# A change to a kernel

A Trainium2 kernel in raw Bass. Each change is traced through the code before it is run; then its result is given, and at the end why.

## The inputs

From the reference program:

~~~python
kernel_name = 'mk_xattn_ffn_d4_seqx_r8_470f25'
~~~

The reference program's inputs, by name, type and shape:

~~~text
x: float32 [4, 512, 128]
ctx_1024: float32 [4, 77, 128]
mask_Bx1xSxS2_ik0: int32 [4, 1, 512, 77]
mask_Bx1xS2_bk0: bool [4, 1, 77]
mask_BxSxS2_ik1: int32 [4, 512, 77]
L0_xattn_Wq: float32 [16, 128, 8]
L0_xattn_Wk: float32 [16, 128, 8]
L0_xattn_Wv: float32 [16, 128, 8]
L0_xattn_out_w: float32 [128, 128]
L0_xattn_out_b: float32 [128]
L0_xattn_coupling: float32 [16]
L0_ffn_fast_b: float32 [16, 16]
L0_ffn_w_fc: float32 [512, 128]
L0_ffn_w_proj: float32 [128, 512]
L0_ffn_u: float32 [512, 16]
L0_ffn_v: float32 [16, 128]
L0_ffn_gate: float32 []
L1_xattn_Wq: float32 [1024, 128]
L1_xattn_Wk: float32 [1024, 128]
L1_xattn_Wv: float32 [1024, 128]
L1_xattn_Wo: float32 [128, 1024]
L1_xattn_bo: float32 [128]
L1_ffn_We: float32 [8, 128, 128]
L1_ffn_be: float32 [8, 128]
L1_ffn_Wg: float32 [128, 8]
L1_ffn_bg: float32 [8]
L2_xattn_Wq: float32 [128, 128]
L2_xattn_Wk: float32 [128, 128]
L2_xattn_Wv: float32 [128, 128]
L2_xattn_Wp: float32 [128, 128]
L2_xattn_bp: float32 [128]
L2_ffn_ln_g: float32 [128]
L2_ffn_ln_b: float32 [128]
L2_ffn_attn_w: float32 [128, 128]
L2_ffn_attn_b: float32 [128]
L2_ffn_gate_w: float32 [128, 8]
L2_ffn_w1: float32 [8, 128, 512]
L2_ffn_b1: float32 [8, 512]
L2_ffn_w2: float32 [8, 512, 128]
L2_ffn_b2: float32 [8, 128]
L2_ffn_next_w: float32 [128, 128]
L2_ffn_next_b: float32 [128]
L3_xattn_wq: float32 [128, 128]
L3_xattn_wk: float32 [128, 128]
L3_xattn_wv: float32 [128, 128]
L3_xattn_w_out: float32 [128, 128]
L3_ffn_attn_nw: float32 [128]
L3_ffn_attn_nb: float32 [128]
L3_ffn_wg: float32 [128, 8]
L3_ffn_inter_w: float32 [8, 128, 512]
L3_ffn_inter_b: float32 [8, 512]
L3_ffn_output_w: float32 [8, 512, 128]
L3_ffn_output_b: float32 [8, 128]
L3_ffn_res_inter_w: float32 [128, 512]
L3_ffn_res_inter_b: float32 [512]
L3_ffn_res_output_w: float32 [512, 128]
L3_ffn_res_output_b: float32 [128]
L3_ffn_res_coef: float32 [128, 2]
~~~

## The kernel

This version passes the check below. Parts that the changes do not touch are left out, as marked.

~~~python
import math
from contextlib import ExitStack
import numpy as np
import concourse.bass as bass
from concourse import mybir
F32 = mybir.dt.float32
BF16 = mybir.dt.bfloat16
I32 = mybir.dt.int32
U32 = mybir.dt.uint32
U8 = mybir.dt.uint8
ALU = mybir.AluOpType
ACT = mybir.ActivationFunctionType
AX = mybir.AxisListType
P = 128
NB = 4
NT = 4
NTOK = NB * NT * P
CK = 77
# ... lines 19 to 27 left out
H16 = 16
BANK_HEADS = [(0, 6), (6, 12), (12, 16)]
ROWS16 = H16 * CK
CHUNKS16 = [(s, min(P, ROWS16 - s)) for s in range(0, ROWS16, P)]
CHUNKS2 = [(0, CK), (CK, CK)]
def head_pieces(chunks):
# ... lines 34 to 39 stand in the diff
    def __init__(self, nc, ctx, name, credit=0):
        self.sem = ctx.enter_context(nc.semaphore(name))
        self.credit = credit
        self.total = credit
        self.base = {}
    def plan(self, phase, per, reps=1):
        self.base[phase] = (self.total, per)
        self.total += per * reps
    def after(self, phase, j=0, b=0):
        base, per = self.base[phase]
        return b * per + (base + j + 1)
class Bank:
    def __init__(self, nc, ctx, name):
        self.t = ctx.enter_context(nc.psum_tensor(name, [P, 512], F32))
        self.full = Event(nc, ctx, name + "_full")
        self.drained = Event(nc, ctx, name + "_drained", credit=1)
    def plan(self, phase, per, reps=1):
        self.full.plan(phase, per, reps)
        self.drained.plan(phase, per, reps)
    def wait_empty(self, pe, phase, j=0, b=0):
        pe.wait_ge(self.drained.sem, self.drained.after(phase, j - 1, b))
    def wait_full(self, eng, phase, j=0, b=0):
        eng.wait_ge(self.full.sem, self.full.after(phase, j, b))
    def wait_drained(self, eng, phase, j=0, b=0):
        eng.wait_ge(self.drained.sem, self.drained.after(phase, j, b))
def spread(ap, axis, n):
    v = ap.unsqueeze(axis)
    shape = list(v.shape)
    shape[axis] = n
    return v.broadcast_to(shape)
STOP = 8
def four_layers(nc, a, out):
    ctx = ExitStack()
    with ctx:
        def sb(name, shape, dt=F32):
            return ctx.enter_context(nc.sbuf_tensor(name, shape, dt))
        def event(name, credit=0):
            return Event(nc, ctx, name, credit)
        S = [Bank(nc, ctx, f"scores{i}") for i in range(3)]
        TB = [Bank(nc, ctx, f"probsT{i}") for i in range(2)]
        O = Bank(nc, ctx, "mixed")
        X = Bank(nc, ctx, "transposed")
        Y = Bank(nc, ctx, "result")
# ... lines 83 to 95 left out
        probT = sb("probT", [P, 10 * P])
        mx = sb("mx", [P, 2, H16])
        rden = sb("rden", [P, 2, H16])
        mix = sb("mix", [P, NT, P])
        mixT = sb("mixT", [P, NT * P])
        hT = sb("hT", [P, NC, 512])
        ident = sb("ident", [P, P])
# ... lines 103 to 109 stand in the diff
        keysT = ctxT[:, :, PAD:PAD + CK]
# ... lines 111 to 117 stand in the diff
        mask3 = sb("mask3", [P, NB * NT, CK], BF16)
        mask_raw = sb("mask_raw", [P, NB * NT, CK], I32)
        src_raw = sb("src_raw", [P, NB, CK], U8)
        src_bias = sb("src_bias", [P, NB, CK], BF16)
        causal = sb("causal", [P, CK])
        w0 = sb("w0", [P, 4, P])
        w3 = sb("w3", [P, 4, P])
        w2 = sb("w2", [P, 4, P])
        wT = sb("wT", [P, 3, P])
        out_wT = sb("out_wT", [P, 2, P])
        rows = sb("rows", [1, 6, P])
        head_bias = sb("head_bias", [P, H16])
# ... lines 130 to 155 left out
        ph = sb("ph", [H16, 24])
        phw = sb("phw", [H16, H16 + 2])
        dg = sb("dg", [H16, H16])
        ones16 = sb("ones16", [H16, P])
# ... lines 160 to 187 left out
        res_w1 = w0[:, :, :].rearrange("p c d -> p (c d)")
# ... lines 189 to 196 left out
        w1oT = big[:, 1, 0:1024].rearrange("p (c d) -> p c d", c=8)
        head_mat = big[:, 1, 1024:3072].rearrange("p (q c d) -> p q c d", q=2, c=8)
        loaded = {}
# ... lines 200 to 205 stand in the diff
        pool_passed = event("pool_passed")
        mv_ready = event("mv_ready")
        ve_ready = event("ve_ready")
# ... lines 209 to 216 left out
        dve_prep = event("dve_prep")
# ... lines 218 to 240 left out
        loads = {n: 0 for n in loaded}
        def load(eng, group, dst, src, **kw):
            loads[group] += 16
            eng.dma_start(dst, src, **kw).then_inc(loaded[group].sem, 16)
# ... lines 245 to 281 left out
        def ln_stats_dve(dve, L, b, j=0):
            if j == 0:
                p = prev_of(L, b)
                if p is None:
                    dve.wait_ge(loaded["x"].sem, 16)
# ... lines 287 to 294 left out
            dve.sem_inc(passed.sem, 1)
# ... lines 296 to 298 left out
        def ln_rstd_pool(pool, L, b, j=0):
            eps = eps12 if (L == "L3f" and j == 1) else eps5
            pool.wait_ge(mv_ready.sem, mv_ready.after(L, j, b))
            pool.tensor_tensor(ve[:, :], mv[:, :, 1], eps[:, :], ALU.add).then_inc(ve_ready.sem, 1)
            pool.wait_ge(ve_ready.sem, ve_ready.after(L, j, b))
            pool.tensor_tensor(rstd[:, :], ve[:, :], minus_half[:, :], ALU.pow).then_inc(rstd_ready.sem, 1)
        def ln_apply_dve(dve, L, b, j=0):
# ... lines 306 to 337 left out
        def front_act(act, L, b, free=None):
# ... lines 339 to 341 left out
            act.activation(xnT[:, :], X.t[:, :], ACT.Copy).then_inc(X.drained.sem, 1)
        def scores_pe(pe, L, b, t, banks=(0, 1, 2)):
# ... lines 344 to 347 left out
            if c["H"] == 16:
                for j in banks:
                    h0, h1 = BANK_HEADS[j]
# ... lines 351 to 365 left out
        def shift_dve(dve, L, b, t):
            c = ATT[L]
            k = 3 if c["bias"] else 1
            H = c["H"]
# ... lines 370 to 378 left out
            if c["bias"]:
                dve.tensor_tensor(m, m, head_bias[:, :], ALU.add).then_inc(max_ready.sem, 1)
                dve.wait_ge(max_ready.sem, max_ready.after(L, k * t + 1, 0) + b * (k * NT))
                dve.tensor_tensor(m, m, head_bias[:, :], ALU.subtract).then_inc(max_ready.sem, 1)
                dve.wait_ge(max_ready.sem, max_ready.after(L, k * t + 2, 0) + b * (k * NT))
            for bk, h0, h1 in parts:
                dve.tensor_tensor(prob[:, t, h0 * CK:h1 * CK].rearrange("p (h k) -> p h k", k=CK),
                                  bk.t[:, 0:(h1 - h0) * CK].rearrange("p (h k) -> p h k", k=CK),
                                  spread(m[:, h0:h1], 2, CK), ALU.subtract).then_inc(bk.drained.sem, 1)
        def exp_act(act, L, b, t):
# ... lines 389 to 393 left out
            n = c["H"] * CK
            act.activation(prob[:, t, 0:n], prob[:, t, 0:n], ACT.Exp, scale=c["scale"]).then_inc(exp_ready.sem, 1)
        def normalise_dve(dve, L, b, t):
            dve.wait_ge(exp_ready.sem, exp_ready.after(L, t, b))
            r = rden[:, t % 2, :]
            dve.tensor_reduce(r, prob[:, t, :].rearrange("p (h k) -> p h k", k=CK), AX.X, ALU.add)\
# ... lines 400 to 402 left out
        def normalise_pool(pool, L, b, t):
            pool.wait_ge(den_ready.sem, den_ready.after(L, 2 * t + 1, 0) + b * (2 * NT))
            v = prob[:, t, :].rearrange("p (h k) -> p h k", k=CK)
            pool.tensor_tensor(v, v, spread(rden[:, t % 2, :], 2, CK), ALU.mult).then_inc(scaled_ready.sem, 1)
        def t_units(L, t):
            if ATT[L]["H"] == 16:
                return [(TB[0], 2 * t, 0, 4), (TB[1], t, 4, 8), (TB[0], 2 * t + 1, 8, 10)]
            return [(TB[t % 2], t // 2, 0, 2)]
        def transposes_pe(pe, L, b, t, units):
            c = ATT[L]
            chunks = CHUNKS16 if c["H"] == 16 else CHUNKS2
            if 0 not in units:
                pass
            elif c["fold"]:
# ... lines 417 to 419 left out
            for k in units:
                bk, u, c0, c1 = t_units(L, t)[k]
                bk.wait_empty(pe, L, u, b)
                for i in range(c0, c1):
                    s, n = chunks[i]
                    last = pe.transpose(bk.t[0:n, (i - c0) * P:(i - c0 + 1) * P], prob[:, t, s:s + n], ident[:, :])
                last.then_inc(bk.full.sem, 1)
# ... lines 427 to 433 stand in the diff
                dst.wait_empty(pe, L, u, b)
                pe.matmul(dst.t[:, 0:P], ones[0:1, :], rows[0:1, c["row"], :], start=True, stop=False)
                for bk, tu, c0, c1 in t_units(L, t):
                    bk.wait_drained(pe, L, tu, b)
                    for i in range(c0, c1):
                        n = chunks[i][1]
                        last = pe.matmul(dst.t[:, 0:P], probT[0:n, i * P:(i + 1) * P], c["V"][0:n, b, i, :],
                                         start=False, stop=i == len(chunks) - 1)
                last.then_inc(dst.full.sem, 1)
            else:
                w = c["dv"] + 1
                O.wait_empty(pe, L, t, b)
                for bk, tu, c0, c1 in t_units(L, t):
# ... lines 447 to 456 stand in the diff
        def probT_act(act, L, b, t, units=(0,)):
            c = ATT[L]
            for k in units:
                bk, u, c0, c1 = t_units(L, t)[k]
                n = P if c["H"] == 16 else CK
                bk.wait_full(act, L, u, b)
                if c1 == 10:
                    r = CHUNKS16[9][1]
                    act.activation(probT[:, c0 * P:(c0 + 1) * P], bk.t[:, 0:P], ACT.Copy)
                    act.activation(probT[0:r, (c0 + 1) * P:c1 * P], bk.t[0:r, P:2 * P], ACT.Copy)\
                        .then_inc(bk.drained.sem, 1)
                else:
                    act.activation(probT[0:n, c0 * P:c1 * P], bk.t[0:n, 0:(c1 - c0) * P], ACT.Copy)\
                        .then_inc(bk.drained.sem, 1)
        def mixed_dve(dve, L, b, t):
            c = ATT[L]
            if c["fold"]:
                bk, u = (O, Y)[t % 2], t // 2
                bk.wait_full(dve, L, u, b)
                ins = dve.tensor_tensor(x[:, b * NT + t, :], x[:, b * NT + t, :], bk.t[:, 0:P], ALU.add)
                ins.then_inc(bk.drained.sem, 1)
                return
            H, dv = c["H"], c["dv"]
            O.wait_full(dve, L, t, b)
            v = O.t[:, 0:H * (dv + 1)].rearrange("p (h e) -> p h e", e=dv + 1)
            r = rden[:, t % 2, 0:H]
            dve.reciprocal(r, v[:, :, dv]).then_inc(den_ready.sem, 1)
            dve.wait_ge(den_ready.sem, den_ready.after(L, t, 0) + b * NT)
            dve.tensor_tensor(mix[:, t, :].rearrange("p (h e) -> p h e", e=dv), v[:, :, 0:dv],
                              spread(r, 2, dv), ALU.mult).then_inc(O.drained.sem, 1)
        def tail_transposes_pe(pe, L, b):
            O.wait_drained(pe, L, NT - 1, b)
            O.wait_empty(pe, L, NT, b)
            for t in range(NT):
                last = pe.transpose(O.t[:, t * P:(t + 1) * P], mix[:, t, :], ident[:, :])
# ... lines 492 to 503 left out
        def tail_act(act, L, b):
# ... lines 505 to 507 left out
            act.activation(mixT[:, :], O.t[:, :], ACT.Copy).then_inc(O.drained.sem, 1)
        def tail_dve(dve, L, b):
            if ATT[L]["fold"]:
                dve.wait_ge(Y.drained.sem, Y.drained.after(L, 1, b))
                dve.wait_ge(O.drained.sem, O.drained.after(L, 1, b))
                dve.sem_inc(x_done.sem, 1)
# ... lines 514 to 519 left out
            dve.sem_inc(x_done.sem, 1)
        def attention_step(eng, name, L, b, t, before=None, ahead=None, front=None, stats=None, tail=None):
# ... lines 522 to 599 left out
        def run_attention(eng, name, L):
# ... lines 601 to 626 left out
            def body(b, last):
# ... lines 628 to 659 left out
                elif name == "act":
                    tail_act(eng, L, b)
                elif name == "dve":
                    tail_dve(eng, L, b)
            front(0)
            head(0, 0)
            head(0, 1)
            with eng.Fori(0, NB - 1) as b:
# ... lines 668 to 766 stand in the diff
                bk.plan(L, 2)
            S[0].plan(L, 2 + NB)
            X.plan(L, 1 + NB)
# ... lines 770 to 774 left out
        def prep1_pe(pe):
            L = "prepL1x"
            pe.wait_ge(loaded["attn1"].sem, LOADS["attn1"])
            def pairs(lhs, rhs, unit):
                for p in range(8):
                    for par, bk in enumerate(pair_banks(p)):
# ... lines 781 to 788 left out
            for i, bk in enumerate((X, Y)):
                bk.wait_empty(pe, L, 0)
                for c in range(4):
                    last = pe.transpose(bk.t[:, c * P:(c + 1) * P], w1o[:, (4 * i + c) * P:(4 * i + c + 1) * P],
                                        ident[:, :])
# ... lines 794 to 796 left out
            for h in range(H16):
                bk = (TB[1], O)[h % 2]
                bk.wait_empty(pe, L, h // 2)
                pe.matmul(bk.t[:, 0:NB * CK], head_mat[:, h % 2, h // 2, :], keysT, start=True, stop=True)\
# ... lines 801 to 816 left out
        def prep1_act(act):
            L = "prepL1x"
            def halves(unit):
                for i in range(2):
                    S[i].wait_full(act, L, unit)
                    act.activation(head_mat[:, 0, 4 * i:4 * i + 4, :], S[i].t[:, :].rearrange("p (c d) -> p c d", c=4),
                                   ACT.Copy).then_inc(S[i].drained.sem, 1)
# ... lines 824 to 834 left out
            for b in range(NB):
# ... lines 836 to 840 left out
                act.activation(V1[0:r, b, 9, :], S[0].t[0:r, P:2 * P], ACT.Copy).then_inc(S[0].drained.sem, 1)
        def prep1_dve(dve):
            L = "prepL1x"
            dve.wait_ge(loaded["mask1"].sem, LOADS["mask1"])
# ... lines 845 to 849 left out
            for b in range(NB):
                v = mask1[:, b * NT:(b + 1) * NT, :]
                dve.tensor_tensor(v, v, spread(src_bias[:, b, :], 1, NT), ALU.min).then_inc(mask_made.sem, 1)
# ... lines 853 to 871 left out
        def prep2_pe(pe):
            L = "prepL2x"
            pe.wait_ge(loaded["attn2"].sem, LOADS["attn2"])
# ... lines 875 to 882 left out
            for h, (bk, src) in enumerate(((S[0], Y), (S[1], O))):
                src.wait_drained(pe, L)
                bk.wait_empty(pe, L)
                pe.matmul(bk.t[:, 0:NB * CK], a2[:, h, :], keysT, start=True, stop=True).then_inc(bk.full.sem, 1)
# ... lines 887 to 891 left out
        def prep2_act(act):
            L = "prepL2x"
            for h, bk in enumerate((Y, O)):
                bk.wait_full(act, L)
                act.activation(a2[:, h, :], bk.t[:, 0:P], ACT.Copy).then_inc(bk.drained.sem, 1)
            X.wait_full(act, L)
            act.activation(wT[:, 0, :], X.t[:, 0:P], ACT.Copy)
            act.activation(out_wT[:, 0, :], X.t[:, P:2 * P], ACT.Copy).then_inc(X.drained.sem, 1)
# ... lines 900 to 922 left out
        def prep_ffn0_dve(dve):
            dve.wait_ge(loaded["ffn0"].sem, LOADS["ffn0"])
            n = 0
            def step(ins):
                nonlocal n
                n += 1
                ins.then_inc(tern.sem, 1)
                dve.wait_ge(tern.sem, n)
# ... lines 931 to 952 left out
            dve.tensor_scalar(bv[:, :], TB[1].t[0:16, 0:P], gate[:, 0:1], None, ALU.mult).then_inc(TB[1].drained.sem, 1)
        TERN_STEPS = 15
        def prep_ffn0_pe(pe):
            L = "prepL0f"
            pe.wait_ge(loaded["ffn0"].sem, LOADS["ffn0"])
# ... lines 958 to 978 left out
        def prep_ffn0_act(act):
            L = "prepL0f"
            TB[0].wait_full(act, L)
            act.activation(lrT[:, :], TB[0].t[0:16, :], ACT.Copy).then_inc(TB[0].drained.sem, 1)
            X.wait_full(act, L)
            act.activation(wfcT[:, :], X.t[:, :], ACT.Copy).then_inc(X.drained.sem, 1)
# ... lines 985 to 1007 left out
        def add_result_dve(dve, L, b):
# ... lines 1009 to 1012 left out
            dve.sem_inc(x_done.sem, 1)
        def run_ffn0(eng, name):
            L = "L0f"
            def squares(b):
                for c, bk in enumerate(FC_BANKS):
                    bk.wait_drained(eng, L, 0, b)
                    eng.tensor_tensor(hT[:, c, :], hT[:, c, :], hT[:, c, :], ALU.mult).then_inc(square_ready.sem, 1)
# ... lines 1020 to 1065 left out
        def run_ffn1(eng, name):
# ... lines 1067 to 1096 left out
            def gate_dve_a(b, k):
                O.wait_full(eng, L, 0, b)
                eng.tensor_tensor(lg[:, :, 0:NE], O.t[:, 0:NT * NE].rearrange("p (t e) -> p t e", t=NT),
                                  spread(bg1[:, :], 1, NT), ALU.add).then_inc(O.drained.sem, 1)
# ... lines 1101 to 1103 left out
            def gate_dve_b(b, k):
                eng.wait_ge(gate_exp.sem, gate_exp.after(L, 0, b))
                eng.sem_inc(passed.sem, 1)
# ... lines 1107 to 1109 left out
                eng.sem_inc(passed.sem, 1)
# ... lines 1111 to 1131 left out
            def combine_dve(b, t):
                xt = x[:, b * NT + t, :]
                m = 6 * t
                for i, bk in enumerate(tile_banks(t)):
                    bk.wait_full(eng, L, t // 2, b)
                    for e in range(4):
                        ins = eng.scalar_tensor_tensor(xt, bk.t[:, e * P:(e + 1) * P], gsel[:, t, 4 * i + e:4 * i + e + 1],
# ... lines 1139 to 1146 left out
            def first(b):
# ... lines 1148 to 1150 left out
                elif name == "act":
                    X.wait_full(eng, L, 0, b)
                    eng.activation(xnT[:, :], X.t[:, :], ACT.Copy).then_inc(logits_in.sem, 1)
            def body(b, last):
# ... lines 1155 to 1164 left out
                elif name == "act":
# ... lines 1166 to 1168 left out
                    eng.activation(gT[:, :], TB[0].t[0:NE, :], ACT.Copy).then_inc(TB[0].drained.sem, 1)
                    if not last:
# ... lines 1171 to 1173 left out
                        eng.activation(mixT[:, :], X.t[:, :], ACT.Copy).then_inc(X.drained.sem, 1)
# ... lines 1175 to 1191 left out
            if name in ("pe", "act"):
                first(0)
                if name == "act":
                    eng.wait_ge(gate_step.sem, gate_step.after(L, 1, 0))
                    eng.activation(ex[:, :, 0:NE], lg[:, :, 0:NE], ACT.Exp).then_inc(gate_exp.sem, 1)
                    eng.activation(mixT[:, :], X.t[:, :], ACT.Copy).then_inc(X.drained.sem, 1)
# ... lines 1198 to 1220 left out
        def run_ffn2(eng, name):
# ... lines 1222 to 1297 left out
            if name == "pe":
                eng.wait_ge(loaded["ffn2"].sem, LOADS["ffn2"])
            if name == "act":
                eng.wait_ge(loaded["ffn2"].sem, LOADS["ffn2"])
            if name == "dve":
                eng.wait_ge(loaded["ffn2"].sem, LOADS["ffn2"])
# ... lines 1304 to 1340 left out
        def run_ffn3(eng, name):
            L = "L3f"
            def front(b):
                if name == "dve":
# ... lines 1345 to 1347 left out
                    eng.tensor_tensor(x_rows(b), x_rows(b), xn[:, :, :], ALU.add).then_inc(base_added.sem, 1)
# ... lines 1349 to 1352 left out
                elif name == "pool":
# ... lines 1354 to 1357 left out
                    eng.sem_inc(pool_passed.sem, 1)
                    eng.tensor_tensor(dst, z[:, :, :], spread(nw_all, 1, NT), ALU.mult).then_inc(normed_ready.sem, 1)
                    eng.wait_ge(normed_ready.sem, normed_ready.after(L, 0, b))
                    eng.sem_inc(pool_passed.sem, 1)
                    eng.tensor_tensor(dst, dst, spread(nb_all, 1, NT), ALU.add).then_inc(normed_ready.sem, 1)
# ... lines 1363 to 1381 left out
            def gate_dve(b):
# ... lines 1383 to 1394 left out
                eng.sem_inc(passed.sem, 1)
# ... lines 1396 to 1398 left out
                eng.sem_inc(passed.sem, 1)
# ... lines 1400 to 1434 left out
            def finish(b):
                if name == "pe":
                    proj_pe(eng, L, b, res_w2, 4, activated)
                elif name == "dve":
                    Y.wait_full(eng, L, 0, b)
                    for t in range(NT):
                        xt = x[:, b * NT + t, :]
                        ins = eng.scalar_tensor_tensor(xt, Y.t[:, t * P:(t + 1) * P],
# ... lines 1443 to 1445 left out
            if name != "pool":
                eng.wait_ge(loaded["ffn3"].sem, LOADS["ffn3"])
            else:
                eng.wait_ge(loaded["ffn3"].sem, LOADS["ffn3"])
# ... lines 1450 to 1500 left out
            elif name == "act":
                for i, bk in enumerate((S[0], S[1], S[2], TB[0])):
                    bk.wait_full(eng, "sent")
                    eng.activation(sentT[:, i * 512:(i + 1) * 512], bk.t[:, :], ACT.Copy).then_inc(bk.drained.sem, 1)
# ... lines 1505 to 1512 left out
            elif name == "dve":
                n = 0
                def step(ins):
                    nonlocal n
                    n += 1
                    ins.then_inc(route_step.sem, 1)
                    eng.wait_ge(route_step.sem, n)
# ... lines 1520 to 1526 left out
                eng.tensor_tensor(weight_of, weight_of, kept, ALU.mult)
                step(eng.tensor_tensor(slot_get, slot, kept, ALU.mult))
                step(eng.tensor_scalar(kept, kept, -float(2 * NTOK), float(2 * NTOK), ALU.mult, ALU.add))
                step(eng.tensor_tensor(slot_put, slot, kept, ALU.add))
# ... lines 1531 to 1535 left out
                for b in range(NB):
                    eng.wait_ge(gathered[b].sem, 16 * NT)
                    for t in range(NT):
                        g = b * NT + t
                        last = eng.scalar_tensor_tensor(x[:, g, :], got[:, g, :], weight_of[:, g:g + 1], x[:, g, :],
                                                        ALU.mult, ALU.add)
                    last.then_inc(x_done.sem, 1)
            elif name == "pool":
# ... lines 1544 to 1555 left out
        def route_constants_pool(pool):
# ... lines 1557 to 1559 left out
            pool.affine_select(out=earlier, in_=earlier, compare_op=ALU.is_gt, fill=0.0, base=0,
                               pattern=[[1, P]], channel_multiplier=-1).then_inc(route_made.sem, 1)
            pool.memset(onesb, 1.0).then_inc(route_made.sem, 1)
# ... lines 1563 to 1569 stand in the diff
        plan_prep1()
        plan_attention("L1x")
        plan_ffn1()
        plan_prep2()
        plan_attention("L2x")
        plan_ffn2()
        plan_prep03("L3x")
# ... lines 1577 to 1597 stand in the diff
            dve.wait_ge(made.sem, MADE)
            n = 1
            def step(ins):
                nonlocal n
                n += 1
# ... lines 1603 to 1612 stand in the diff
                step(dve.tensor_scalar(ph[:, 5:6], ph[:, 4:5], ROUND, -TWO_PI, ALU.subtract, ALU.mult))
# ... lines 1614 to 1635 stand in the diff
        @block.sync
        def _(sp):
            load(sp, "x", x[:, :, :], a["x"].rearrange("b (t p) d -> p (b t) d", p=P))
            load(sp, "ctx", ctx_tok[:, :, :], a["ctx_1024"].rearrange("b k d -> k b d"))
            for i, n in enumerate(("Wq", "Wk", "Wv")):
                load(sp, "w0", w0[:, i, :].rearrange("d (h k) -> d h k", h=H16),
                     a["L0_xattn_" + n].rearrange("h d k -> d h k"))
            load(sp, "w0", w0[:, 3, :], a["L0_xattn_out_w"])
            load(sp, "w0", rows[0:1, 0, :], a["L0_xattn_out_b"].rearrange("(a n) -> a n", a=1))
            load(sp, "const", phw[:, 0:H16], a["phase_weights"])
            load(sp, "const", phw[:, 16:17], a["phase_intrinsic"])
            load(sp, "const", ph[:, 7:8], a["L0_xattn_coupling"].rearrange("(n a) -> n a", a=1))
# ... lines 1648 to 1668 left out
            for i, n in enumerate(("Wq", "Wk", "Wv", "Wp")):
# ... lines 1670 to 1721 left out
            for n in loaded:
                if loads[n]:
                    sp.wait_ge(loaded[n].sem, loads[n])
        @block.gpsimd
        def _(pool):
            for bk in BANKS:
                pool.sem_inc(bk.drained.sem, 1)
            k = [0]
            def step(ins):
                k[0] += 1
                ins.then_inc(pool_step.sem, 1)
                pool.wait_ge(pool_step.sem, k[0])
            pool.memset(ident[:, :], 0.0)
# ... lines 1735 to 1739 left out
            pool.memset(grid[:, :, :], 1.0)
            step(pool.memset(ctxT[:, :, :], 0.0))
            step(pool.affine_select(out=ident[:, :], in_=ident[:, :], compare_op=ALU.not_equal, fill=1.0, base=0,
                                    pattern=[[-1, P]], channel_multiplier=1))
            pool.tensor_copy(identb[:, :], ident[:, :])
            pool.memset(V2[:, :, :, 64], 1.0)
            step(pool.memset(causal[:, :], 0.0))
            step(pool.affine_select(out=causal[:, :], in_=causal[:, :], compare_op=ALU.is_ge, fill=-1e13, base=0,
                                    pattern=[[-1, CK]], channel_multiplier=1))
            step(pool.iota(iota8[:, :], pattern=[[1, NE]], base=0, channel_multiplier=0,
                           allow_small_or_imprecise_dtypes=True))
            step(pool.affine_select(out=blk[:, :], in_=blk[:, :], compare_op=ALU.is_ge, fill=0.0, base=0,
# ... lines 1752 to 1765 stand in the diff
            for L in LAYERS:
                if L in ATT:
                    run_attention(pool, "pool", L)
# ... lines 1769 to 1773 left out
                    run_ffn2(pool, "pool")
                if L == "L3f":
                    route_constants_pool(pool)
# ... lines 1777 to 1786 stand in the diff
                    prep2_act(act)
                if L == "L0f":
                    prep_ffn0_act(act)
# ... lines 1790 to 1795 left out
                if L == "L2f":
                    run_ffn2(act, "act")
                if L == "L3f":
# ... lines 1799 to 1808 stand in the diff
                    prep2_dve(dve)
                if L == "L0f":
                    prep_ffn0_dve(dve)
                if L == "L3x":
                    dve.wait_ge(loaded["mask3"].sem, LOADS["mask3"])
                    dve.tensor_scalar(mask3[:, :, :], mask_raw[:, :, :], 1.0, MASKED, ALU.is_equal, ALU.mult)\
                        .then_inc(mask_made.sem, 1)
                if L == "L1f":
                    dve.wait_ge(loaded["ffn1"].sem, LOADS["ffn1"])
# ... lines 1818 to 1823 left out
                if L == "L2f":
                    run_ffn2(dve, "dve")
                if L == "L3f":
# ... lines 1827 to 1836 stand in the diff
                    prep2_pe(pe)
                if L == "L0f":
                    prep_ffn0_pe(pe)
                if L == "L1x":
                    pe.wait_ge(mask_made.sem, 2 + NB)
                if L == "L3x":
                    pe.wait_ge(mask_made.sem, 3 + NB)
                if L == "L1f":
                    pe.wait_ge(loaded["ffn1"].sem, LOADS["ffn1"])
# ... lines 1846 to 1855 left out
def phase_tables():
    side = 4
    w = np.zeros((H16, H16), np.float32)
    for i in range(H16):
# ... lines 1860 to 1863 left out
    f = np.asarray([[1.0 + 0.1 * h] for h in range(H16)], np.float32)
# ... lines 1865 to 1890 left out
~~~

## The check

Each version is built for the chip and then run in the instruction-level simulator with its race detector on. The run must end, and the outputs must be finite and agree with the reference within bounds. A version can fail by a data race, a semaphore race, a deadlock, NaN or inf, wrong values, a read of memory that it has not written, or a refusal by the build. The simulator fills memory that was never written with NaN and refuses most reads of bytes that still belong to an earlier tile. The race detector takes semaphore waits and drains, with what follows from them, as order. Queue order serves between TensorE's matmuls and transposes, except in the row-tile case below; on another engine it does not order a compute instruction's write after an earlier compute instruction's read, whatever the distance. It also counts as data races, when nothing orders them, two engines on one PSUM bank and 32-partition quadrant, reads included; two matmuls from different row tiles of one tiling mode into one bank and quadrant; and two Pool instructions in which different Q7 cores both read or both write the same 16 partitions, the cores being counted from each operand's start partition. A wait on an engine's compute instruction covers its earlier compute instructions. Most reads of SBUF or PSUM bytes last written under another tensor's name are refused, padding included.

## Change 1, to the kernel above

~~~diff
--- before.py
+++ after.py
@@ -34,6 +34,7 @@
     return [(c, h) for c, (s, n) in enumerate(chunks) for h in range(s // CK, (s + n - 1) // CK + 1)]
 PIECES16 = head_pieces(CHUNKS16)
 PIECES2 = head_pieces(CHUNKS2)
+CHUNK_HEAD = [min(s // CK, H16 - 3) for s, _ in CHUNKS16]
 PAD = P
 T_UNITS = [(0, 4), (4, 8), (8, 10)]
 class Event:
@@ -103,7 +104,7 @@
         identb = sb("identb", [P, P], BF16)
         ones = sb("ones", [1, P])
         blk = sb("blk", [P, H16])
-        grid = sb("grid", [P, 10, H16])
+        grid = sb("grid", [P, 10, 3])
         ctx_all = sb("ctx_tok", [P, NB, P])
         ctx_tok = ctx_all[0:CK, :, :]
         ctxT = sb("ctxT", [P, NB, PAD + CK + PAD])
@@ -111,7 +112,7 @@
         GA = sb("GA", [P, NB, H16, CK])
         GB = sb("GB", [P, NB, H16, CK])
         G2 = sb("G2", [P, NB, 2, CK])
-        V03 = sb("V03", [P, NB, len(PIECES16), 9])
+        V03 = sb("V03", [P, NB, 10, 3, 9])
         V1 = sb("V1", [P, NB, 10, P])
         V2 = sb("V2", [P, NB, 2, 65])
         mask1 = sb("mask1", [P, NB * NT, CK], BF16)
@@ -200,6 +201,7 @@
         for n in ("x", "const", "w0", "ctx", "mask1", "mask3", "ffn0", "attn1", "ffn1", "attn2", "ffn2", "attn3", "ffn3"):
             loaded[n] = event("loaded_" + n)
         made = event("constants_made")
+        rep_made = event("repeated_keys_made")
         pool_step = event("pool_step")
         stats_ready = event("stats_ready")
         passed = event("passed")
@@ -427,7 +429,6 @@
         def mix_pe(pe, L, b, t):
             c = ATT[L]
             chunks = CHUNKS16 if c["H"] == 16 else CHUNKS2
-            pieces = PIECES16 if c["H"] == 16 else PIECES2
             first = True
             if c["fold"]:
                 dst, u = (O, Y)[t % 2], t // 2
@@ -447,10 +448,11 @@
                     bk.wait_drained(pe, L, tu, b)
                     for i in range(c0, c1):
                         n = chunks[i][1]
-                        q = [k for k, (cc, _) in enumerate(pieces) if cc == i]
-                        h0 = pieces[q[0]][1]
-                        last = pe.matmul(O.t[:, h0 * w:(h0 + len(q)) * w], probT[0:n, i * P:(i + 1) * P],
-                                         c["V"][0:n, b, q[0]:q[0] + len(q), :],
+                        if c["H"] == 16:
+                            h0, nh, v = CHUNK_HEAD[i], 3, c["V"][0:n, b, i, :, :]
+                        else:
+                            h0, nh, v = i, 1, c["V"][0:n, b, i, :]
+                        last = pe.matmul(O.t[:, h0 * w:(h0 + nh) * w], probT[0:n, i * P:(i + 1) * P], v,
                                          start=first, stop=i == len(chunks) - 1, skip_group_check=True)
                         first = False
                 last.then_inc(O.full.sem, 1)
@@ -668,99 +670,108 @@
                 body(b, False)
             body(NB - 1, True)
         WINDOW = lambda b, c, h, n: ctxT[:, b, PAD + P * c - CK * h:PAD + P * c - CK * h + n]
+        PREP03_PARTS = 9
+        repT = probT[:, 0:NB * 3 * CK].rearrange("p (b r k) -> p b (r k)", b=NB, r=3)
         def plan_prep03(L):
-            X.plan("prep" + L, 2)
-            O.plan("prep" + L, 1)
+            X.plan("prep" + L, 1)
+            if L == "L0x":
+                O.plan("prep" + L, 1)
             Y.plan("prep" + L, 1)
             for bk in S:
                 bk.plan("prep" + L, NB)
             TB[0].plan("prep" + L, 2)
-            TB[1].plan("prep" + L, 2)
             dve_prep.plan("prep" + L, NB)
-        def prep03_pe(pe, L):
+        def prep03_pe(pe, L, part):
             ph_ = "prep" + L
-            if L == "L0x":
-                pe.wait_ge(made.sem, MADE)
-                pe.wait_ge(loaded["ctx"].sem, 16)
+            first = L == "L0x"
+            wk, wq, wv = (w0[:, 1, :], wT[:, 0, :], w0[:, 2, :]) if first else (wT[:, 1, :], w3[:, 0, :], wT[:, 2, :])
+            if part == 0:
                 X.wait_empty(pe, ph_, 0)
-                for b in range(NB):
-                    last = pe.transpose(X.t[:, b * CK:(b + 1) * CK], ctx_tok[:, b, :], ident[0:CK, 0:CK])
+                if first:
+                    pe.wait_ge(made.sem, MADE)
+                    pe.wait_ge(loaded["ctx"].sem, 16)
+                    for b in range(NB):
+                        last = pe.transpose(X.t[:, b * CK:(b + 1) * CK], ctx_tok[:, b, :], ident[0:CK, 0:CK])
+                else:
+                    pe.wait_ge(loaded["attn3"].sem, LOADS["attn3"])
+                    for i in range(3):
+                        last = pe.transpose(X.t[:, i * P:(i + 1) * P], w3[:, 1 + i, :], ident[:, :])
                 last.then_inc(X.full.sem, 1)
-                pe.wait_ge(loaded["w0"].sem, LOADS["w0"])
-                O.wait_empty(pe, ph_, 0)
-                pe.transpose(O.t[:, 0:P], w0[:, 0, :], ident[:, :]).then_inc(O.full.sem, 1)
-                wk, wq, wv = w0[:, 1, :], wT[:, 0, :], w0[:, 2, :]
-                X.wait_empty(pe, ph_, 1)
-                pe.transpose(X.t[:, 0:P], w0[:, 0, :], ident[:, :]).then_inc(X.full.sem, 1)
-            else:
-                pe.wait_ge(loaded["attn3"].sem, LOADS["attn3"])
-                X.wait_empty(pe, ph_, 0)
-                for i in range(3):
-                    last = pe.transpose(X.t[:, i * P:(i + 1) * P], w3[:, 1 + i, :], ident[:, :])
-                last.then_inc(X.full.sem, 1)
-                O.wait_empty(pe, ph_, 0)
-                pe.transpose(O.t[:, 0:P], w3[:, 0, :], ident[:, :]).then_inc(O.full.sem, 1)
-                X.wait_empty(pe, ph_, 1)
-                pe.transpose(X.t[:, 0:P], w3[:, 0, :], ident[:, :]).then_inc(X.full.sem, 1)
-                wk, wq, wv = wT[:, 1, :], w3[:, 0, :], wT[:, 2, :]
-            Y.wait_empty(pe, ph_, 0)
-            X.wait_drained(pe, ph_, 0)
-            pe.matmul(Y.t[:, 0:NB * CK], wk, keysT, start=True, stop=True).then_inc(Y.full.sem, 1)
-            for b in range(NB):
-                bk = TB[b % 2]
-                bk.wait_empty(pe, ph_, b // 2)
-                for i, (c, h) in enumerate(PIECES16):
-                    n = CHUNKS16[c][1]
-                    last = pe.matmul(bk.t[0:n, i * 8:(i + 1) * 8], WINDOW(b, c, h, n), wv[:, h * 8:(h + 1) * 8],
-                                     start=True, stop=True)
-                last.then_inc(bk.full.sem, 1)
-            O.wait_drained(pe, ph_, 0)
-            for b in range(NB):
+                if first:
+                    pe.wait_ge(loaded["w0"].sem, LOADS["w0"])
+                    O.wait_empty(pe, ph_, 0)
+                    pe.transpose(O.t[:, 0:P], w0[:, 0, :], ident[:, :]).then_inc(O.full.sem, 1)
+            elif part == 1:
+                Y.wait_empty(pe, ph_, 0)
+                X.wait_drained(pe, ph_, 0)
+                pe.matmul(Y.t[:, 0:NB * CK], wk, keysT, start=True, stop=True).then_inc(Y.full.sem, 1)
+            elif part in (2, 4):
+                u = (part - 2) // 2
+                if u == 0:
+                    pe.wait_ge(rep_made.sem, 1 if first else 2)
+                TB[0].wait_empty(pe, ph_, u)
+                for i in range(2):
+                    for c, (s0, n) in enumerate(CHUNKS16):
+                        k0, h0 = s0 % CK, CHUNK_HEAD[c]
+                        last = pe.matmul(TB[0].t[0:n, (10 * i + c) * 24:(10 * i + c + 1) * 24],
+                                         repT[:, 2 * u + i, k0:k0 + n], wv[:, h0 * 8:(h0 + 3) * 8],
+                                         start=True, stop=True)
+                last.then_inc(TB[0].full.sem, 1)
+            elif part >= 5:
+                b = part - 5
+                if b == 0 and first:
+                    O.wait_drained(pe, ph_, 0)
                 pe.wait_ge(dve_prep.sem, dve_prep.after(ph_, b))
                 for j, (h0, h1) in enumerate(BANK_HEADS):
                     S[j].wait_empty(pe, ph_, b)
                     pe.matmul(S[j].t[:, 0:(h1 - h0) * CK], wq, prob[:, b, h0 * CK:h1 * CK], start=True, stop=True)\
                         .then_inc(S[j].full.sem, 1)
-        def prep03_act(act, L):
+        def prep03_act(act, L, part):
             ph_ = "prep" + L
-            if L == "L0x":
-                act.wait_ge(made.sem, MADE)
-                X.wait_full(act, ph_, 0)
-                act.activation(keysT, X.t[:, 0:NB * CK].rearrange("p (b k) -> p b k", b=NB), ACT.Copy)\
-                    .then_inc(X.drained.sem, 1)
-            else:
-                X.wait_full(act, ph_, 0)
-                act.activation(wT[:, 1:3, :], X.t[:, 0:2 * P].rearrange("p (i d) -> p i d", i=2), ACT.Copy)
-                act.activation(out_wT[:, 1, :], X.t[:, 2 * P:3 * P], ACT.Copy).then_inc(X.drained.sem, 1)
-            O.wait_full(act, ph_, 0)
-            act.activation(wT[:, 0, :], O.t[:, 0:P], ACT.Copy).then_inc(O.drained.sem, 1)
-            X.wait_full(act, ph_, 1)
-            act.activation(z[:, 0, :], X.t[:, 0:P], ACT.Copy).then_inc(X.drained.sem, 1)
-            for b in range(NB):
+            if part == 0:
+                if L == "L0x":
+                    act.wait_ge(made.sem, MADE)
+                    X.wait_full(act, ph_, 0)
+                    act.activation(keysT, X.t[:, 0:NB * CK].rearrange("p (b k) -> p b k", b=NB), ACT.Copy)\
+                        .then_inc(X.drained.sem, 1)
+                    O.wait_full(act, ph_, 0)
+                    act.activation(wT[:, 0, :], O.t[:, 0:P], ACT.Copy).then_inc(O.drained.sem, 1)
+                else:
+                    X.wait_full(act, ph_, 0)
+                    act.activation(wT[:, 1:3, :], X.t[:, 0:2 * P].rearrange("p (i d) -> p i d", i=2), ACT.Copy)
+                    act.activation(out_wT[:, 1, :], X.t[:, 2 * P:3 * P], ACT.Copy).then_inc(X.drained.sem, 1)
+            elif part >= 5:
+                b = part - 5
                 for j, (h0, h1) in enumerate(BANK_HEADS):
                     S[j].wait_full(act, ph_, b)
                     act.activation(GA[:, b, h0:h1, :], S[j].t[:, 0:(h1 - h0) * CK].rearrange("p (h k) -> p h k", k=CK),
                                    ACT.Copy).then_inc(S[j].drained.sem, 1)
-        def prep03_dve(dve, L):
+        def prep03_dve(dve, L, part):
             ph_ = "prep" + L
-            if L == "L0x":
-                dve.wait_ge(made.sem, MADE)
-            Y.wait_full(dve, ph_, 0)
-            for b in range(NB):
+            if part == 1:
+                X.wait_drained(dve, ph_, 0)
+                for r in range(3):
+                    last = dve.tensor_copy(repT[:, :, r * CK:(r + 1) * CK], keysT)
+                last.then_inc(rep_made.sem, 1)
+            if part in (2, 3, 4, 6):
+                b = (2, 3, 4, 6).index(part)
+                Y.wait_full(dve, ph_, 0)
                 dve.tensor_tensor(prob[:, b, :].rearrange("p (h k) -> p h k", k=CK),
                                   spread(Y.t[:, b * CK:(b + 1) * CK], 1, H16), spread(blk[:, :], 2, CK), ALU.mult)\
                     .then_inc(dve_prep.sem, 1)
-            dve.wait_ge(dve_prep.sem, dve_prep.after(ph_, NB - 1))
-            dve.sem_inc(Y.drained.sem, 1)
-            for b in range(NB):
-                bk = TB[b % 2]
-                bk.wait_full(dve, ph_, b // 2)
-                n_full = sum(1 for c, h in PIECES16 if CHUNKS16[c][1] == P)
+                if b == NB - 1:
+                    dve.wait_ge(dve_prep.sem, dve_prep.after(ph_, NB - 1))
+                    dve.sem_inc(Y.drained.sem, 1)
+            if part in (3, 5):
+                u = (part - 3) // 2
+                TB[0].wait_full(dve, ph_, u)
                 r = CHUNKS16[9][1]
-                dve.tensor_copy(V03[:, b, 0:n_full, 0:8], bk.t[:, 0:8 * n_full].rearrange("p (i e) -> p i e", e=8))
-                dve.tensor_copy(V03[0:r, b, n_full:, 0:8],
-                                bk.t[0:r, 8 * n_full:8 * len(PIECES16)].rearrange("p (i e) -> p i e", e=8))\
-                    .then_inc(bk.drained.sem, 1)
+                for i in range(2):
+                    v = TB[0].t[:, i * 240:(i + 1) * 240].rearrange("p (c m e) -> p c m e", c=10, m=3)
+                    g = spread(grid[:, :, :], 3, 8)
+                    dve.tensor_tensor(V03[:, 2 * u + i, 0:9, :, 0:8], v[:, 0:9, :, :], g[:, 0:9, :, :], ALU.mult)
+                    last = dve.tensor_tensor(V03[0:r, 2 * u + i, 9, :, 0:8], v[0:r, 9, :, :], g[0:r, 9, :, :], ALU.mult)
+                last.then_inc(TB[0].drained.sem, 1)
         def plan_prep1():
             L = "prepL1x"
             for bk in (S[1], S[2], TB[0]):
@@ -1563,7 +1574,8 @@
         POOL_STEPS = 9
         LOADS = {}
         MADE = 1
-        Y.plan("phase", 11)
+        PHB = TB[1]
+        PHB.plan("phase", 11)
         plan_prep03("L0x")
         plan_attention("L0x")
         plan_ffn0()
@@ -1577,21 +1589,25 @@
         plan_attention("L3x")
         plan_ffn3()
         WAVES = 10
+        PHB = TB[1]
         phase_d = event("phase_dve")
         phase_a = event("phase_act")
-        def phase_pe(pe):
-            pe.wait_ge(loaded["const"].sem, LOADS["const"])
+        def start_pe(pe):
             for i in range(WAVES):
-                if i:
+                if i == 0:
+                    pe.wait_ge(loaded["const"].sem, LOADS["const"])
+                    pe.wait_ge(phase_d.sem, 1)
+                else:
                     pe.wait_ge(phase_a.sem, i)
-                else:
-                    pe.wait_ge(phase_d.sem, 1)
-                Y.wait_empty(pe, "phase", i)
-                pe.matmul(Y.t[0:H16, 0:1], phw[:, 0:H16], ph[:, 0:1], start=True, stop=True).then_inc(Y.full.sem, 1)
+                PHB.wait_empty(pe, "phase", i)
+                pe.matmul(PHB.t[0:H16, 0:1], phw[:, 0:H16], ph[:, 0:1], start=True, stop=True)\
+                    .then_inc(PHB.full.sem, 1)
+                if i < PREP03_PARTS:
+                    prep03_pe(pe, "L0x", i)
             pe.wait_ge(phase_d.sem, 1 + 5 * WAVES + 4)
-            Y.wait_empty(pe, "phase", WAVES)
-            pe.matmul(Y.t[:, 0:H16], ones16[:, :], dg[:, :], start=True, stop=True).then_inc(Y.full.sem, 1)
-        def phase_dve(dve):
+            PHB.wait_empty(pe, "phase", WAVES)
+            pe.matmul(PHB.t[:, 0:H16], ones16[:, :], dg[:, :], start=True, stop=True).then_inc(PHB.full.sem, 1)
+        def start_dve(dve):
             dve.memset(ph[:, 0:1], 0.0).then_inc(phase_d.sem, 1)
             dve.memset(ones16[:, :], 1.0)
             dve.wait_ge(loaded["const"].sem, LOADS["const"])
@@ -1603,10 +1619,10 @@
                 ins.then_inc(phase_d.sem, 1)
                 dve.wait_ge(phase_d.sem, n)
             for i in range(WAVES):
-                Y.wait_full(dve, "phase", i)
-                dve.tensor_scalar(ph[:, 1:2], Y.t[0:H16, 0:1], ph[:, 7:8], phw[:, 16:17], ALU.mult, ALU.add)\
-                    .then_inc(Y.drained.sem, 1)
-                Y.wait_drained(dve, "phase", i)
+                PHB.wait_full(dve, "phase", i)
+                dve.tensor_scalar(ph[:, 1:2], PHB.t[0:H16, 0:1], ph[:, 7:8], phw[:, 16:17], ALU.mult, ALU.add)\
+                    .then_inc(PHB.drained.sem, 1)
+                PHB.wait_drained(dve, "phase", i)
                 step(dve.tensor_scalar(ph[:, 2:3], ph[:, 1:2], 0.01, None, ALU.mult))
                 step(dve.tensor_scalar(ph[:, 3:4], ph[:, 2:3], 1.0 / TWO_PI, None, ALU.mult))
                 step(dve.tensor_scalar(ph[:, 4:5], ph[:, 3:4], ROUND, None, ALU.add))
@@ -1614,22 +1630,24 @@
                 if i:
                     dve.wait_ge(phase_a.sem, i)
                 step(dve.tensor_tensor(ph[:, 6:7], ph[:, 5:6], ph[:, 2:3], ALU.add))
+                if i < PREP03_PARTS:
+                    prep03_dve(dve, "L0x", i)
             step(dve.tensor_scalar(ph[:, 3:4], ph[:, 6:7], -1.0, None, ALU.mult))
             step(dve.tensor_tensor(ph[:, 1:2], ph[:, 6:7], ph[:, 3:4], ALU.min))
             step(dve.tensor_scalar(ph[:, 2:3], ph[:, 1:2], math.pi / 2, None, ALU.add))
             dve.wait_ge(phase_a.sem, WAVES + 1)
             step(dve.tensor_scalar(dg[:, :], ident[0:H16, 0:H16], ph[:, 8:9], 0.1, ALU.mult, ALU.mult))
-            Y.wait_full(dve, "phase", WAVES)
-            dve.tensor_copy(head_bias[:, :], Y.t[:, 0:H16]).then_inc(Y.drained.sem, 1)
-            Y.wait_drained(dve, "phase", WAVES)
-        def phase_act(act):
+            PHB.wait_full(dve, "phase", WAVES)
+            dve.tensor_copy(head_bias[:, :], PHB.t[:, 0:H16]).then_inc(PHB.drained.sem, 1)
+            PHB.wait_drained(dve, "phase", WAVES)
+        def start_act(act):
             for i in range(WAVES):
                 act.wait_ge(phase_d.sem, 1 + 5 * (i + 1))
                 act.activation(ph[:, 0:1], ph[:, 6:7], ACT.Sin).then_inc(phase_a.sem, 1)
+                if i < PREP03_PARTS:
+                    prep03_act(act, "L0x", i)
             act.wait_ge(phase_d.sem, 1 + 5 * WAVES + 3)
             act.activation(ph[:, 8:9], ph[:, 2:3], ACT.Sin).then_inc(phase_a.sem, 1)
-        def neighbours_loaded():
-            pass
         LOADS.update({"const": 48, "w0": 80, "ctx": 16, "ffn0": 96, "attn1": 80, "mask1": 32, "ffn1": 64,
                       "attn2": 80, "attn3": 64, "ffn2": 160, "mask3": 16, "ffn3": 14 * 16})
         block = ctx.enter_context(nc.Block())
@@ -1752,14 +1770,15 @@
                                     pattern=[[-8, H16]], channel_multiplier=1))
             step(pool.affine_select(out=blk[:, :], in_=blk[:, :], compare_op=ALU.is_ge, fill=0.0, base=7,
                                     pattern=[[8, H16]], channel_multiplier=-1))
-            step(pool.affine_select(out=grid[:, :, :], in_=grid[:, :, :], compare_op=ALU.is_ge, fill=0.0, base=0,
-                                    pattern=[[P, 10], [-CK, H16]], channel_multiplier=1))
-            step(pool.affine_select(out=grid[:, :, :], in_=grid[:, :, :], compare_op=ALU.is_ge, fill=0.0, base=CK - 1,
-                                    pattern=[[-P, 10], [CK, H16]], channel_multiplier=-1))
-            for c in range(10):
-                q = [i for i, (cc, _) in enumerate(PIECES16) if cc == c]
-                h0 = PIECES16[q[0]][1]
-                last = pool.tensor_copy(V03[:, :, q[0]:q[0] + len(q), 8], spread(grid[:, c, h0:h0 + len(q)], 1, NB))
+            for c, h0 in enumerate(CHUNK_HEAD):
+                last = pool.affine_select(out=grid[:, c, :], in_=grid[:, c, :], compare_op=ALU.is_ge, fill=0.0,
+                                          base=P * c - CK * h0, pattern=[[-CK, 3]], channel_multiplier=1)
+            step(last)
+            for c, h0 in enumerate(CHUNK_HEAD):
+                last = pool.affine_select(out=grid[:, c, :], in_=grid[:, c, :], compare_op=ALU.is_ge, fill=0.0,
+                                          base=CK - 1 - P * c + CK * h0, pattern=[[CK, 3]], channel_multiplier=-1)
+            step(last)
+            last = pool.tensor_copy(V03[:, :, :, :, 8], spread(grid[:, :, :], 1, NB))
             last.then_inc(made.sem, 1)
             assert k[0] == POOL_STEPS, k
             pool.memset(hT[:, :, :], 0.0).then_inc(zeros_made.sem, 1)
@@ -1777,10 +1796,11 @@
                     run_ffn3(pool, "pool")
         @block.scalar
         def _(act):
-            phase_act(act)
+            start_act(act)
             for L in LAYERS:
-                if L in ("L0x", "L3x"):
-                    prep03_act(act, L)
+                if L == "L3x":
+                    for part in range(PREP03_PARTS):
+                        prep03_act(act, L, part)
                 if L == "L1x":
                     prep1_act(act)
                 if L == "L2x":
@@ -1799,10 +1819,11 @@
                     run_ffn3(act, "act")
         @block.vector
         def _(dve):
-            phase_dve(dve)
+            start_dve(dve)
             for L in LAYERS:
-                if L in ("L0x", "L3x"):
-                    prep03_dve(dve, L)
+                if L == "L3x":
+                    for part in range(PREP03_PARTS):
+                        prep03_dve(dve, L, part)
                 if L == "L1x":
                     prep1_dve(dve)
                 if L == "L2x":
@@ -1827,10 +1848,11 @@
                     run_ffn3(dve, "dve")
         @block.tensor
         def _(pe):
-            phase_pe(pe)
+            start_pe(pe)
             for L in LAYERS:
-                if L in ("L0x", "L3x"):
-                    prep03_pe(pe, L)
+                if L == "L3x":
+                    for part in range(PREP03_PARTS):
+                        prep03_pe(pe, L, part)
                 if L == "L1x":
                     prep1_pe(pe)
                 if L == "L2x":
~~~

### Trace

1. Hunks in order.
- `CHUNK_HEAD` is new. `grid` shrinks to [P,10,3] and `V03` grows to [P,NB,10,3,9]. Event `rep_made` is new.
- `mix_pe` uses three heads per chunk when H is 16, and one when it is 2.
- prep03 is cut into 9 parts. It drops X unit 1 with the `z` copy, all TB[1] use, and O for L3x. `repT` is a view of `probT`. V is built in TB[0] only, two batches per unit, and masked by `grid`.
- The phase loop moves from Y to TB[1] (`PHB`), with part i after wave i on PE, DVE and ACT.
- The Pool code builds the new `grid` and column 8 of V03. L3x calls all parts in sequence.

2. Head table. The chunk starts 0,128,...,1152 give s//77 = 0,1,3,4,6,8,9,11,13,14; the cap at 13 makes `CHUNK_HEAD` 0,1,3,4,6,8,9,11,13,13. Can a chunk hold a head outside its three? Chunk 8 covers rows 1024 to 1151, which are heads 13 and 14. Chunk 9 covers 1152 to 1231, heads 14 and 15, within 13..15. Elsewhere k0+128 ≤ 204 < 231, so three heads always suffice. All 16 heads appear, and h0+3 ≤ 16 keeps `wv[:, h0 * 8:(h0 + 3) * 8]` inside 128 columns.

3. Mask. The first select keeps p + 128c - 77(h0+m) ≥ 0, the second keeps 76 - 128c + 77(h0+m) - p ≥ 0. Together they say that row 128c+p belongs to head h0+m. For c=9, p=0, m=1: 1152-1078 = 74, kept; m=0 gives 151, dropped. Each group of ten selects touches separate c slices, then `step(last)` waits, which covers the earlier nine. There were two grid steps before and two now, so `POOL_STEPS = 9` still holds. The `memset` of `grid` lies before several completed steps.

4. Replicated keys. Row p of chunk c needs key (128c+p)%77. `repT[:, 2 * u + i, k0:k0 + n]` supplies column k0+p of a 77-periodic run. The largest end is at most 76+128 = 204 ≤ 231; chunk 9 has k0 = 74 and n = 80, ending at 154. `probT` has 1280 columns and the view takes 4·231 = 924. All 231 columns of each batch are written by the three copies, under the name `probT`.

5. TB[0] layout. Unit u holds i=0,1 with (10i+c)·24, ending at 480 ≤ 512, one bank. Every matmul is `start=True, stop=True` on its own columns, so a later `first_mm` clears bits only and keeps earlier data, as the Trainium skill states on its PSUM page. The DVE reads chunks 0 to 8 on all partitions and chunk 9 on 0:80, exactly what was written. Only one tensor input comes from PSUM, the other being `grid`. The patterns merge to few dims: `grid` is 27 contiguous by 8 broadcast, V03's (c,m) has steps 27 = 3·9. Legal.

6. V03 readers. `mix_pe` reads 0:n, and n=80 for chunk 9, so its unwritten rows 80 and up are not read. Columns 0:8 are finished by DVE before `last.then_inc(TB[0].drained.sem, 1)`; the attention's `bk.wait_empty` on TB[0] orders PE after both units. Column 8 comes from Pool, closed by `made`, for which DVE has `dve.wait_ge(made.sem, MADE)` and PE waits in part 0.

7. O accumulation. Chunk 0 starts with columns 0:27. Chunk 1 writes 9:36: heads 1 and 2 have their bits set and add, head 3 overwrites. Chunk 9 adds on 13..15. Only the first matmul has start, so no partial sum loses its bits. Foreign heads add 0 times a finite number. For H=2, h0=i and nh=1 give columns 0:65 and 65:130, as the two-chunk list gave before.

8. Interleaving in L0x, does it lock?
- Wave 0: PE issues the phase matmul, then part 0, which waits for `made`, ctx and w0; none depends on PE. ACT does sine 0, then copies X and O.
- Wave 1: PE needs `phase_a` 1, posted before ACT's part 0. Part 1 waits X drained, then writes Y. DVE part 1 waits X drained, copies, and posts `rep_made` 1.
- Wave 2: PE part 2 waits that 1 and fills TB[0]. DVE part 2 makes prob 0.
- Wave 3: DVE makes prob 1 and waits TB[0] full, which PE posted in part 2.
- Wave 4: PE part 4 waits TB[0] drained by DVE part 3, and DVE makes prob 2.
- Wave 5: DVE drains unit 1, filled by PE part 4. PE part 5 needs `dve_prep` 1.
- Parts 6, 7, 8 on PE need prob 1, 2, 3; prob 3 comes from DVE part 6. S banks are emptied by ACT parts 5 to 8, each after the PE part of its number. Wave 9 has no part.
No cycle appears. The five steps per wave keep 1+5(i+1) right, since prep parts post to other semaphores.

9. L3x runs the same parts without waves. DVE part 3 waits TB[0] unit 0 from PE part 2, which needs only `rep_made` 2 from DVE part 1. DVE part 5 waits PE part 4, which needs DVE part 3. ACT waits for S at part 5. It ends. The removed transpose of w3[:,0] fed `wT[:, 0, :]`, whereas L3x uses `w3[:, 0, :]` as wq; nothing printed there misses it.

10. Is overwriting `probT` with `repT` in L3x a race with L2x? PE's earlier reads precede its X transposes, ACT's earlier writes precede its X copy, and DVE waits `X.wait_drained(dve, ph_, 0)`. A wait on an instruction covers earlier ones, so both are closed. Afterwards ACT's `probT` writes wait TB full, posted by PE after its repT reads, which themselves waited `rep_made`. Ordered again.

11. Counters. X now gets one full and one drain per prep, O one in L0x only, TB[0] two, TB[1] none from prep and 11 from phase, Y one drain by the `sem_inc` after all four prob products. All match the plans. Ten waves plus the last matmul make 11 on TB[1], and attention's first TB[1] use waits for them. The phase matmul and the DVE read alternate through full and drained, so the bank is never shared. `rep_made` has one incrementer, and its second increment follows PE's first wait through the whole model.

12. Other hazards. `prob` b is written by DVE on separate rows after Y full, read by PE after `dve_prep`, and later overwritten by shift after S full from attention. `keysT` is written once in L0x by ACT before X.drained, and both readers wait for that. `wT[:, 0, :]` is read in part 5 after O drained. K=16 phase matmuls go to TB[1], away from the others.

13. Space: V03 grows from 25·9·4·4 = 3600 B to 4320 B, grid falls from 640 to 120 B; net about +200 B. The full total cannot be formed from the printed lines. Left-out uses of `grid` or `z`, if any, are unseen.

14. Weighing: no fault stands. The riskiest new access is the DVE write of `repT` into `probT` at L3x, closed by `X.wait_drained(dve, ph_, 0)`. Next is the masked V write, closed by the TB[0] drain. The forecast is a pass, with small residual risk in space and unseen lines.

Verdict before the run: it passes the check (chance of passing: 86 in 100).

### Result

The version passed the check.

## Why change 1 passed

A near version deadlocked:

~~~text
DeadlockException: Deadlock detected!
simulate(): machine quiescent with 59 timeline(s) still parked — deadlock:
  core 0 I-1509: parked on SemWait { wait: SyncWait { sync_type: semaphore, id: 108, ant_name: Some("probsT1_full"), wait_mode: sem_ge_imm, wait_value: Some(5), wait_reg: None }, receive_overhead_ns: 7 }
  core 0 I-220: parked on SemWait { wait: SyncWait { sync_type: semaphore, id: 135, ant_name: Some("mv_ready"), wait_mode: sem_ge_imm, wait_value: Some(1), wait_reg: None }, receive_overhead_ns: 35 }
[cut]
~~~

From that version to this one:

~~~diff
--- before.py
+++ after.py
@@ -706,6 +706,6 @@
                 X.wait_drained(pe, ph_, 0)
                 pe.matmul(Y.t[:, 0:NB * CK], wk, keysT, start=True, stop=True).then_inc(Y.full.sem, 1)
-            elif part in (2, 3):
-                u = part - 2
+            elif part in (2, 4):
+                u = (part - 2) // 2
                 if u == 0:
                     pe.wait_ge(rep_made.sem, 1 if first else 2)
@@ -754,6 +754,6 @@
                     last = dve.tensor_copy(repT[:, :, r * CK:(r + 1) * CK], keysT)
                 last.then_inc(rep_made.sem, 1)
-            if part in (2, 3, 4, 5):
-                b = part - 2
+            if part in (2, 3, 4, 6):
+                b = (2, 3, 4, 6).index(part)
                 Y.wait_full(dve, ph_, 0)
                 dve.tensor_tensor(prob[:, b, :].rearrange("p (h k) -> p h k", k=CK),
@@ -763,6 +763,6 @@
                     dve.wait_ge(dve_prep.sem, dve_prep.after(ph_, NB - 1))
                     dve.sem_inc(Y.drained.sem, 1)
-            if part in (6, 7):
-                u = part - 6
+            if part in (3, 5):
+                u = (part - 3) // 2
                 TB[0].wait_full(dve, ph_, u)
                 r = CHUNKS16[9][1]
~~~

The rule is in the code: each engine takes its stream in order, so a drain that PE awaits must be reachable on DVE before DVE needs PE's next phase matmul.

The place where the two versions part is the reuse of `TB[0]`. PE's unit 1, `elif part in (2, 4):`, waits for the drain of unit 0. DVE posts it under `if part in (3, 5):`. DVE's wave 3 needs no `PHB` matmul after the fourth, which PE issues before part 4; unit 0 was filled in part 2. So DVE drains in wave 3 and PE passes in wave 4. Unit 1 is then filled in part 4 and drained in part 5.

In the near version PE took unit 1 in part 3 (`u = part - 2`), while DVE drained under `if part in (6, 7):`. PE would stop in wave 3 after its fourth matmul. DVE in wave 4 awaits the fifth: `PHB` is `TB[1]`, its full counter starts at 0, and `after("phase", 4)` is 5. The message shows exactly `probsT1_full` with `wait_value: Some(5)`. PE's own wait on the `TB[0]` drain is not in the printed part of the message; it follows from `TB[0].wait_empty(pe, ph_, u)` and the two part numbers. The `mv_ready` wait is likely Pool, downstream.

On a chip. No chip run of this version is shown, and a pass in the simulator leaves that open.

The trace in hindsight. The forecast was right. Step 8 decided it: it walks the waves and pairs PE part 4 with the drain in DVE part 3, which is the order the near version broke.

Step 9 has one false phrase: PE part 2 "needs only `rep_made` 2". The code also has `TB[0].wait_empty(pe, ph_, u)` there. Earlier drains meet it, so the conclusion stands.

The result settles, for this run, step 13's doubt about space and unseen uses of `grid` or `z`.

To carry over. When preparation is cut into parts between the waves of another cross-engine loop, check for each bank reuse that the draining engine reaches its drain without needing a wave matmul that the waiting engine issues only later.
